# Setup-phase semaphores regrouped by the buffer they guard, with named tile size in the scratch-tensor addressing

A Trainium2 kernel in raw Bass, reviewed for correctness before it was run.

## The reference

~~~python
import numpy as np
import jax
import jax.numpy as jnp
def _softmax(x, axis=-1):
    return jax.nn.softmax(x, axis=axis)
def _gelu(x):
    return jax.nn.gelu(x, approximate=True)
def _silu(x):
    return jax.nn.silu(x)
def _sigmoid(x):
    return jax.nn.sigmoid(x)
def _layernorm(x, axis=-1, eps=1e-5):
    m = jnp.mean(x, axis=axis, keepdims=True)
    v = jnp.var(x, axis=axis, keepdims=True)
    return (x - m) / jnp.sqrt(v + eps)
def _scatter_add(tgt, idx, src, axis=0):
    return tgt.at[idx].add(src)
def _segment_sum(src, seg, n):
    return jax.ops.segment_sum(src, seg, n)
kernel_name = 'mk_conv_seq_d1_conv_nchw32_0fd8ea'
def setup_inputs(seed: int = 0):
    np.random.seed(seed)
    _w = jnp.asarray
    def _rec_inputs():
        import jax
        import jax.numpy as jnp
        _gk = jax.random.key(seed)
        x = -7.109e-05 + 0.9999 * jax.random.normal(jax.random.fold_in(_gk, 1), (8, 32, 512, 512), jnp.float32)
        return x
    x = _rec_inputs()
    def _L0_conv_setup():
        import jax, jax.numpy as jnp
        import numpy as np
        from jax import lax
        B, CIN, COUT, H, W, K, KS = (8, 32, 32, 512, 512, 4, 3)
        EPS = 1e-05
        key = jax.random.key(seed)
        ks = jax.random.split(key, 4)
        x = jax.random.normal(ks[0], (B, CIN, H, W), jnp.float32)
        kernels = jax.random.normal(ks[1], (K, COUT, CIN, KS, KS), jnp.float32) * 0.05
        w_att = jax.random.normal(ks[2], (K, CIN), jnp.float32) * 0.1
        b_att = jax.random.normal(ks[3], (K,), jnp.float32) * 0.01
        gamma = jnp.ones((COUT,), jnp.float32)
        beta = jnp.zeros((COUT,), jnp.float32)
        return {'x': x, 'kernels': kernels, 'w_att': w_att, 'b_att': b_att, 'gamma': gamma, 'beta': beta}
    _L0_conv_all = _L0_conv_setup()
    _L0_conv_in = {k: v for k, v in _L0_conv_all.items() if k in ('kernels', 'w_att', 'b_att', 'gamma', 'beta', )}
    del _L0_conv_all
    return {
        "x": x,
        "L0_conv_kernels": _L0_conv_in["kernels"],
        "L0_conv_w_att": _L0_conv_in["w_att"],
        "L0_conv_b_att": _L0_conv_in["b_att"],
        "L0_conv_gamma": _L0_conv_in["gamma"],
        "L0_conv_beta": _L0_conv_in["beta"],
    }
def reference(x, L0_conv_kernels, L0_conv_w_att, L0_conv_b_att, L0_conv_gamma, L0_conv_beta):
    import jax
    import jax.numpy as jnp
    def _L0_conv_ref(x, kernels, w_att, b_att, gamma, beta):
        import jax, jax.numpy as jnp
        import numpy as np
        from jax import lax
        B, CIN, COUT, H, W, K, KS = (8, 32, 32, 512, 512, 4, 3)
        EPS = 1e-05
        pooled = x.mean(axis=(2, 3))
        att = jax.nn.softmax(pooled @ w_att.T + b_att, axis=1)
        k_comb = jnp.einsum('bk,koiuv->boiuv', att, kernels)
        def conv_one(xi, wi):
            return lax.conv_general_dilated(xi[None], wi, window_strides=(1, 1), padding='SAME', dimension_numbers=('NCHW', 'OIHW', 'NCHW'))[0]
        out = jax.vmap(conv_one)(x, k_comb)
        mean = out.mean(axis=(0, 2, 3))
        var = out.var(axis=(0, 2, 3))
        scale = (gamma * lax.rsqrt(var + EPS))[None, :, None, None]
        out = (out - mean[None, :, None, None]) * scale + beta[None, :, None, None]
        return jnp.maximum(out, 0.0)
    def _gn(v, G=16, eps=1e-5):
        B_, C_, H_, W_ = v.shape
        g = v.reshape(B_, G, C_ // G, H_, W_)
        m = jnp.mean(g, axis=(2, 3, 4), keepdims=True)
        s = jnp.var(g, axis=(2, 3, 4), keepdims=True)
        return ((g - m) / jnp.sqrt(s + eps)).reshape(v.shape)
    def _ln_c(v, eps=1e-6):
        m = jnp.mean(v, axis=1, keepdims=True)
        s = jnp.var(v, axis=1, keepdims=True)
        return (v - m) / jnp.sqrt(s + eps)
    def _ln_t(v, eps=1e-5):
        m = jnp.mean(v, axis=-1, keepdims=True)
        s = jnp.var(v, axis=-1, keepdims=True)
        return (v - m) / jnp.sqrt(s + eps)
    def _to_tokens(v):
        B_, C_, H_, W_ = v.shape
        return v.reshape(B_, C_, H_ * W_).transpose(0, 2, 1)
    def _from_tokens(t, like):
        B_, C_, H_, W_ = like.shape
        return t.transpose(0, 2, 1).reshape(B_, C_, H_, W_)
    x = _L0_conv_ref(x, L0_conv_kernels, L0_conv_w_att, L0_conv_b_att, L0_conv_gamma, L0_conv_beta)
    return x
_drawn_inputs = setup_inputs
def setup_inputs(seed=0):
    import zlib
    import numpy as np
    out = dict(_drawn_inputs(seed))
    spreads = {'L0_conv_gamma': (1.0, 0.2), 'L0_conv_beta': (0.0, 0.1)}
    factors = {'L0_conv_w_att': 56.985, 'L0_conv_b_att': 4.224}
    for name, (base, spread) in spreads.items():
        noise = np.random.default_rng([zlib.crc32(name.encode()), seed]).standard_normal(out[name].shape)
        drawn = base * np.exp(spread * noise) if base else spread * noise
        out[name] = jnp.asarray(drawn.astype(out[name].dtype))
    for name, factor in factors.items():
        out[name] = (out[name] * factor).astype(out[name].dtype)
    return out
~~~

## The kernel before

This version passed the check below.

~~~python
from contextlib import ExitStack
import concourse.bass as bass
from concourse import mybir
ALU = mybir.AluOpType
ACT = mybir.ActivationFunctionType
AX_X = mybir.AxisListType.X
F32 = mybir.dt.float32
F32R = mybir.dt.float32r
P = 128
EPS = 1e-5
def dynamic_conv_batchnorm_relu(
    nc: bass.Bass,
    x: bass.AP,
    kernels: bass.AP,
    w_att: bass.AP,
    b_att: bass.AP,
    gamma: bass.AP,
    beta: bass.AP,
    out: bass.AP,
):
    B, CI, H, W = x.shape
    K, CO, _, KS, _ = kernels.shape
    assert (CI, CO, KS) == (32, 32, 3) and K * CO == P
    TAPS = KS + 1
    X = W // 2
    WIN = 8
    TILES = H // (2 * WIN)
    LOADED = WIN // 2 + 1
    PAIRS = 2
    G = P // CI
    ROW = 2 * (X + 3)
    ODD = X + 3
    FLAT = H * W // P
    BANK = 512
    CHUNKS = TILES * 4
    PIXELS = B * H * W
    RING_OUT = 4
    RING_IN = 8
    assert TILES % 2 == 0 and CI == TILES
    with ExitStack() as ctx:
        def sb(name, shape, dt=F32):
            return ctx.enter_context(nc.sbuf_tensor(name, shape, dt))
        def sem(name):
            return ctx.enter_context(nc.semaphore(name))
        PITCH = CO * 2 * WIN * W + 1024
        raws = [nc.dram_tensor(f"raw_conv{i}", [B // 2 * TILES, PITCH], F32, kind="Internal").ap() for i in range(2)]
        arena = sb("arena", [P, 4, FLAT])
        raw_tile = arena[:, 0:2, :].rearrange("p s (w c) -> p s w c", w=WIN)
        norm_tile = arena[:, :, :].rearrange("p s (j r c f) -> p s f r j c", j=2, r=2, f=2)
        x_tile = sb("x_tile", [P, 2, LOADED, W])
        ahead = sb("ahead", [P, RING_IN - 1, FLAT])
        read_tile = [ahead[:, i, :] for i in range(RING_IN - 1)]
        read_tile += [x_tile[:, 0, :, :].rearrange("p v x -> p (v x)")[:, 0:FLAT]]
        head = sb("head", [P, 2, WIN + 1, ROW], F32R)
        rest = sb("rest", [P, 2, WIN + 1, ROW], F32R)
        w_head = sb("w_head", [P, TAPS, P], F32R)
        w_rest = sb("w_rest", [P, TAPS, P], F32R)
        w_sum = sb("w_sum", [P, TAPS * P])
        w_each = sb("w_each", [P, K, TAPS, CO, 2, 2])
        k_raw = ahead[:, 0, 0:CI * KS * KS].rearrange("p (i u v) -> p i u v", i=CI, u=KS)
        k_rows = ahead[:, 1, 0:2 * KS * P].rearrange("p (r v g i) -> p r v g i", r=2, v=KS, g=G)
        ident = ahead[:, 2, 0:P]
        ones = sb("ones", [P, P])
        same_channel = sb("same_channel", [P, CO, G])
        zeros = sb("zeros", [CI, W])
        sums = sb("sums", [P, CI])
        pooled = sb("pooled", [P, CI])
        watt = sb("watt", [P, K, CI])
        batt = sb("batt", [P, K])
        prod = sb("prod", [P, K, CI])
        logit = sb("logit", [P, K])
        small = sb("small", [P, 4])
        expo = sb("expo", [P, K])
        att = sb("att", [P, K])
        stats = sb("stats", [P, CHUNKS, 6])
        triples = sb("triples", [P, B, 3])
        count = sb("count", [P, 1])
        sample_mv = sb("sample_mv", [P, 2])
        total = sb("total", [P, 2])
        own = sb("own", [P, 4])
        by_channel = sb("by_channel", [P, 8, CO])
        gam = sb("gam", [P, CO])
        bet = sb("bet", [P, CO])
        scale = sb("scale", [P, CO])
        shift = sb("shift", [P, CO])
        ps = ctx.enter_context(nc.psum_tensor("ps", [P, 8, BANK], F32))
        params_loaded = sem("params_loaded")
        kernels_loaded = sem("kernels_loaded")
        first_loaded = [sem(f"first_loaded{i}") for i in range(4)]
        x_loaded = [sem(f"x_loaded{i}") for i in range(2)]
        pool_loaded = [sem(f"pool_loaded{i}") for i in range(2)]
        raw_written = [sem(f"raw_written{i}") for i in range(2)]
        read_loaded = [sem(f"read_loaded{i}") for i in range(RING_IN)]
        out_written = [sem(f"out_written{i}") for i in range(RING_OUT)]
        pool_summed = sem("pool_summed")
        zeros_set = sem("zeros_set")
        consts_set = sem("consts_set")
        sel_cleared = sem("sel_cleared")
        k_rows_set = sem("k_rows_set")
        taps_turned = sem("taps_turned")
        w_each_done = sem("w_each_done")
        pool_total = sem("pool_total")
        pool_total_read = sem("pool_total_read")
        logits_ready = sem("logits_ready")
        exp_ready = sem("exp_ready")
        w_sum_chain = sem("w_sum_chain")
        w_head_ready = sem("w_head_ready")
        w_rest_ready = sem("w_rest_ready")
        att_chain = sem("att_chain")
        head_ready = sem("head_ready")
        rest_ready = sem("rest_ready")
        odd_head_low_ready = sem("odd_head_low_ready")
        odd_head_up_ready = sem("odd_head_up_ready")
        odd_rest_ready = sem("odd_rest_ready")
        pair_done = sem("pair_done")
        raw_copied = sem("raw_copied")
        stats_done = sem("stats_done")
        aggr_done = sem("aggr_done")
        fin_chain = sem("fin_chain")
        mean_ready = sem("mean_ready")
        var_ready = sem("var_ready")
        dev_ready = sem("dev_ready")
        meansum_ready = sem("meansum_ready")
        varsum_ready = sem("varsum_ready")
        sqrt_ready = sem("sqrt_ready")
        scale_ready = sem("scale_ready")
        normalised = sem("normalised")
        ATT_STEPS = 4
        W_SUM_STEPS = 2 + K
        def tiles_of_sample(eng, b, step):
            step(b, 0, 0)
            step(b, 1, 1)
            with eng.Fori(1, TILES // 2 - 1) as j:
                step(b, 2 * j, 0)
                step(b, 2 * j + 1, 1)
            step(b, TILES - 2, 0)
            step(b, TILES - 1, 1)
        def all_samples(eng, sample):
            sample(0, 0)
            with eng.Fori(1, B // 2) as b:
                sample(b, 0)
            with eng.Fori(B // 2, B - 1) as b:
                sample(b, 1)
            sample(B - 1, 1)
        def fixed(v):
            return isinstance(v, int)
        def pooled_beside(t, slot):
            if fixed(t) and t < 2:
                return [(2 * t, 0), (2 * t + 1, 1)]
            if fixed(t) and t >= TILES - 2:
                return []
            return [(t + 2, slot)]
        block = ctx.enter_context(nc.Block())
        @block.sync
        def _(sp):
            sp.dma_start(k_raw[:, :, :, :], kernels.rearrange("k o i u v -> (k o) i u v")).then_inc(kernels_loaded, 16)
            def load_channel(b, c, slot, signal):
                src = x[bass.ds(b, 1), bass.ds(c, 1), :, :].rearrange("b c (p h) w -> (b c p) (h w)", p=P)
                sp.dma_start(arena[:, slot, :], src).then_inc(signal, 16)
            for c in range(4):
                load_channel(0, c, c, first_loaded[c])
            sp.dma_start(watt[:, :, :], w_att.partition_broadcast(P)).then_inc(params_loaded, 16)
            sp.dma_start(batt[:, :], b_att.partition_broadcast(P)).then_inc(params_loaded, 16)
            sp.dma_start(gam[:, :], gamma.partition_broadcast(P)).then_inc(params_loaded, 16)
            sp.dma_start(bet[:, :], beta.partition_broadcast(P)).then_inc(params_loaded, 16)
            def load_x(b, t, slot):
                top, bottom = fixed(t) and t == 0, fixed(t) and t == TILES - 1
                for g in range(G):
                    cuts = [(0, LOADED if g < 2 else LOADED - 1)]
                    if bottom and g == 1:
                        cuts = [(0, LOADED - 1), (LOADED - 1, LOADED)]
                    if not bottom and g == 0:
                        cuts = [(0, 1), (1, LOADED)]
                    for v0, v1 in cuts:
                        dst = x_tile[g * CI:(g + 1) * CI, slot, v0:v1, :]
                        if (top and g == 0 and v0 == 0) or (bottom and g == 1 and v0 == LOADED - 1):
                            src = zeros[:, :].unsqueeze(1)
                        else:
                            at = 2 * WIN * t + 4 * v0 - (4 if g == 0 else 0)
                            src = x[bass.ds(b, 1), :, bass.ds(at, 4 * (v1 - v0)), :]
                            src = src.rearrange("b c (v o) x -> (b c) v o x", o=4)[:, :, (g - 1) % 4, :]
                        sp.dma_start(dst, src).then_inc(x_loaded[slot], 16)
            with sp.Fori(1, CI // 4) as u:
                for s in range(4):
                    sp.wait_ge(pool_summed, 4 * u + s - 3)
                    load_channel(0, 4 * u + s, s, first_loaded[s])
            def tile(b, t, slot, channels):
                n = TILES * b + t
                if fixed(n) and n == 0:
                    sp.wait_ge(zeros_set, 2)
                if not fixed(n) or n >= 2:
                    sp.wait_ge(rest_ready, n - 1)
                load_x(b, t, slot)
                if fixed(b) and b == B - 1:
                    return
                for c, s in channels:
                    sp.wait_ge(pool_summed, CI * (b + 1) + c - 1)
                    load_channel(b + 1, c, 2 + s, pool_loaded[s])
            def sample(b, i):
                tile(b, 0, 0, [])
                tile(b, 1, 1, [(0, 0), (1, 1)])
                tile(b, 2, 0, [(2, 0), (3, 1)])
                with sp.Fori(1, TILES // 2 - 2) as j:
                    tile(b, 2 * j + 1, 1, [(2 * j + 2, 0)])
                    tile(b, 2 * j + 2, 0, [(2 * j + 3, 1)])
                tile(b, TILES - 3, 1, [(CI - 2, 0)])
                tile(b, TILES - 2, 0, [(CI - 1, 1)])
                tile(b, TILES - 1, 1, [])
            all_samples(sp, sample)
            def read(b, c, slot, i):
                tiles = raws[i][bass.ds(TILES * (b - i * B // 2), TILES), 0:PITCH - 1024]
                tiles = tiles.rearrange("t (o q w x) -> t o q w x", o=CO, q=G, w=WIN)
                for jb in range(G):
                    src = tiles[:, bass.ds(c, 1), :, 2 * jb:2 * jb + 2, :].rearrange("t o q j x -> (t o) q (j x)")
                    dst = read_tile[slot][jb:P:G, :].rearrange("p (q x) -> p q x", q=G)
                    sp.dma_start(dst, src).then_inc(read_loaded[slot], 16)
            def write(b, c, slot):
                dst = out[bass.ds(b, 1), bass.ds(c, 1), :, :].rearrange("b c (p r) x -> (b c p) (r x)", p=P)
                slot = slot % RING_OUT
                sp.dma_start(dst, arena[:, slot, :]).then_inc(out_written[slot], 16)
            for s in range(2):
                sp.wait_ge(raw_written[s], 16 * TILES // 2)
            for s in range(RING_IN):
                if s == RING_IN - 1:
                    sp.wait_ge(rest_ready, B * TILES)
                read(0, s, s, 0)
            for s in range(2):
                sp.wait_ge(raw_written[s], 16 * B * TILES // 2)
            def ring(b, u, next_b, next_u, i):
                for s in range(RING_IN):
                    sp.wait_ge(normalised, 2 * (CO * b + RING_IN * u + s) + 2)
                    if next_b is not None:
                        read(next_b, RING_IN * next_u + s, s, i)
                    write(b, RING_IN * u + s, s)
            def channels(b, i):
                with sp.Fori(0, CO // RING_IN - 1) as u:
                    ring(b, u, b, u + 1, i)
            LAST_U = CO // RING_IN - 1
            for i in range(2):
                with sp.Fori(i * B // 2, (i + 1) * B // 2 - 1) as b:
                    channels(b, i)
                    ring(b, LAST_U, b + 1, 0, i)
                b = (i + 1) * B // 2 - 1
                channels(b, i)
                if i == 0:
                    ring(b, LAST_U, b + 1, 0, 1)
                else:
                    ring(b, LAST_U, None, None, 1)
            for s in range(RING_OUT):
                sp.wait_ge(out_written[s], 16 * B * CO // RING_OUT)
        @block.gpsimd
        def _(pool):
            nc.gpsimd.memset(zeros[:, :], 0.0).then_inc(zeros_set, 1)
            nc.gpsimd.memset(x_tile[2 * CI:P, :, LOADED - 1, :], 0.0).then_inc(zeros_set, 1)
            pool.wait_ge(zeros_set, 2)
            nc.gpsimd.memset(ident[:, :], 0.0).then_inc(sel_cleared, 1)
            nc.gpsimd.memset(same_channel[:, :, :], 0.0).then_inc(sel_cleared, 1)
            nc.gpsimd.memset(ones[:, :], 1.0).then_inc(consts_set, 1)
            pool.wait_ge(sel_cleared, 2)
            nc.gpsimd.affine_select(out=ident[:, :], in_=ident[:, :], compare_op=ALU.not_equal, fill=1.0,
                                    base=0, pattern=[[-1, P]], channel_multiplier=1).then_inc(consts_set, 1)
            for off in range(G):
                pool.wait_ge(sel_cleared, 2 + off)
                nc.gpsimd.affine_select(out=same_channel[:, :, :], in_=same_channel[:, :, :],
                                        compare_op=ALU.not_equal, fill=1.0 / G, base=-off,
                                        pattern=[[-G, CO], [0, G]],
                                        channel_multiplier=1).then_inc(sel_cleared, 1)
        def split_view(t, slot):
            return t[:, slot, 0:WIN + 1:2, :].rearrange("p w (f c) -> p w f c", f=2)[:, :, :, 0:X]
        def x_view(slot):
            return x_tile[:, slot, :, :].rearrange("p w (c f) -> p w f c", f=2)
        def upper_of_odd(t, slot):
            return t[2 * CI:P, slot, 1:WIN:2, :], t[0:2 * CI, slot, 2:WIN + 1:2, :].bitcast(F32)
        def lower_of_odd(t, slot):
            return t[0:2 * CI, slot, 1:WIN:2, :], t[2 * CI:P, slot, 0:WIN:2, :].bitcast(F32)
        @block.scalar
        def _(act):
            def sum_channel(c, slot):
                nc.scalar.activation(arena[:, slot, :], arena[:, slot, :], ACT.Copy,
                                     accum_out=sums[:, bass.ds(c, 1)]).then_inc(pool_summed, 1)
            def sum_next(b, c, s):
                act.wait_ge(pool_loaded[s], 8 * (CI * (b - 1) + c - s) + 16)
                sum_channel(c, 2 + s)
            def exponentials(b):
                act.wait_ge(logits_ready, b + 1)
                nc.scalar.activation(expo[:, :], logit[:, :], ACT.Exp, bias=small[:, 0:1],
                                     accum_out=small[:, 1:2]).then_inc(exp_ready, 1)
            def split_head(b, t, slot):
                act.wait_ge(x_loaded[slot], 40 * (TILES * b + t - slot) + 80)
                nc.scalar.activation(split_view(head, slot), x_view(slot), ACT.Copy).then_inc(head_ready, 1)
            def split_w_head(b):
                act.wait_ge(w_sum_chain, W_SUM_STEPS * (b + 1))
                if not fixed(b) or b > 0:
                    act.wait_ge(pair_done, PAIRS * TILES * b)
                nc.scalar.activation(w_head[:, :, :].rearrange("p s m -> p (s m)"), w_sum[:, :],
                                     ACT.Copy).then_inc(w_head_ready, 1)
            def copy_head(n, slot):
                act.wait_ge(head_ready, n + 1)
                to, of = lower_of_odd(head, slot)
                nc.scalar.activation(to, of, ACT.Copy).then_inc(odd_head_low_ready, 1)
            def copy_pair(n, half, slot):
                act.wait_ge(pair_done, PAIRS * n + half + 1)
                bank = 4 * slot + 2 * half
                nc.scalar.activation(raw_tile[:, slot, 4 * half:4 * half + 4, :].rearrange("p w c -> p (w c)"),
                                     ps[:, bank:bank + 2, :].rearrange("p a n -> p (a n)"),
                                     ACT.Copy).then_inc(raw_copied, 1)
            def write_raw(n, slot, i):
                act.wait_ge(raw_copied, PAIRS * n + PAIRS)
                dst = raws[i][bass.ds(n - i * B // 2 * TILES, 1), 0:PITCH - 1024].rearrange("n (p x) -> (n p) x", p=P)
                act.dma_start(dst, raw_tile[:, slot, :, :].rearrange("p w x -> p (w x)")).then_inc(raw_written[slot], 16)
            with act.Fori(0, CI // 4) as u:
                for s in range(4):
                    act.wait_ge(first_loaded[s], 16 * u + 16)
                    sum_channel(4 * u + s, s)
            exponentials(0)
            act.wait_ge(zeros_set, 2)
            split_head(0, 0, 0)
            split_w_head(0)
            copy_head(0, 0)
            def step(b, t, slot, i):
                n = TILES * b + t
                other = 1 - slot
                if not (fixed(t) and t == 0):
                    copy_pair(n - 1, 1, other)
                    write_raw(n - 1, other, i)
                last = fixed(n) and n == B * TILES - 1
                if not last:
                    if fixed(t) and t == TILES - 1:
                        split_head(b + 1, 0, other)
                    else:
                        split_head(b, t + 1, other)
                    copy_head(n + 1, other)
                pool_next(b, t, slot)
                if not fixed(n) or n >= 2:
                    act.wait_ge(raw_written[slot], 8 * (n - slot))
                    act.wait_ge(stats_done, PAIRS * n - 2)
                copy_pair(n, 0, slot)
                if fixed(t) and t == TILES - 1:
                    if not (fixed(b) and b == B - 1):
                        split_w_head(b + 1)
                    copy_pair(n, 1, slot)
                    write_raw(n, slot, i)
            def pool_next(b, t, slot):
                if fixed(b) and b == B - 1:
                    return
                if fixed(t) and t == 0:
                    act.wait_ge(pool_total, b + 1)
                for c, s in pooled_beside(t, slot):
                    sum_next(b + 1, c, s)
                if fixed(t) and t == TILES - 2:
                    exponentials(b + 1)
            all_samples(act, lambda b, i: tiles_of_sample(act, b, lambda b, t, slot: step(b, t, slot, i)))
            act.wait_ge(varsum_ready, 1)
            nc.scalar.activation(by_channel[:, 2, :], by_channel[:, 1, :], ACT.Sqrt).then_inc(sqrt_ready, 1)
            act.wait_ge(scale_ready, 1)
            def normalise(b, u, first=False):
                for s in range(RING_IN):
                    act.wait_ge(read_loaded[s], 64 * (CO // RING_IN * b + u) + 64)
                    so = s % RING_OUT
                    if not first or s >= RING_OUT:
                        act.wait_ge(out_written[so], 16 * (CO // RING_OUT * b + RING_IN // RING_OUT * u + s // RING_OUT))
                    elif s < 2:
                        act.wait_ge(raw_written[s], 16 * B * TILES // 2)
                    c = bass.ds(RING_IN * u + s, 1)
                    source = read_tile[s].rearrange("p (r f j x) -> p f r j x", r=2, f=2, j=2)
                    for f in range(2):
                        nc.scalar.activation(norm_tile[:, so, f, :, :, :], source[:, f, :, :, :], ACT.Relu,
                                             bias=shift[:, c], scale=scale[:, c]).then_inc(normalised, 1)
            normalise(0, 0, first=True)
            with act.Fori(1, CO // RING_IN) as u:
                normalise(0, u)
            with act.Fori(1, B) as b:
                with act.Fori(0, CO // RING_IN) as u:
                    normalise(b, u)
        @block.vector
        def _(dve):
            for t in (head, rest):
                pads = t[:, :, :, :].rearrange("p s w (f c) -> p (s w) f c", f=2)[:, :, :, X:]
                nc.vector.memset(pads.bitcast(F32), 0.0).then_inc(k_rows_set, 1)
            nc.vector.memset(w_each[:, :, :, :, :, :], 0.0).then_inc(k_rows_set, 1)
            nc.vector.memset(k_rows[:, :, :, :, :], 0.0).then_inc(k_rows_set, 1)
            nc.vector.memset(triples[:, :, :], float(H * W // G)).then_inc(k_rows_set, 1)
            dve.wait_ge(kernels_loaded, 16)
            dve.wait_ge(k_rows_set, 4)
            for ro in range(2):
                nc.vector.tensor_copy(k_rows[:, ro, :, ro:ro + KS, :],
                                      k_raw[:, :, :, :].rearrange("p i u v -> p v u i")).then_inc(k_rows_set, 1)
            dve.wait_ge(taps_turned, 1)
            for ro in range(2):
                for dx in range(KS):
                    i = ro * KS + dx
                    turned = ps[:, i // 4, (i % 4) * P:(i % 4 + 1) * P].rearrange("p (k o) -> p k o", k=K)
                    for f in range(2):
                        last = nc.vector.tensor_copy(w_each[:, :, dx + f, :, ro, f], turned)
            last.then_inc(w_each_done, 1)
            def attention(b):
                k0 = ATT_STEPS * b
                dve.wait_ge(pool_total, b + 1)
                nc.vector.tensor_scalar(pooled[:, :], ps[:, 3, 0:CI], 1.0 / (H * W), None,
                                        ALU.mult).then_inc(pool_total_read, 1)
                dve.wait_ge(pool_total_read, b + 1)
                nc.vector.tensor_tensor(prod[:, :, :], watt[:, :, :],
                                        pooled[:, :].unsqueeze(1).to_broadcast([P, K, CI]),
                                        ALU.mult).then_inc(att_chain, 1)
                dve.wait_ge(att_chain, k0 + 1)
                nc.vector.tensor_reduce(logit[:, :], prod[:, :, :], AX_X, ALU.add).then_inc(att_chain, 1)
                dve.wait_ge(att_chain, k0 + 2)
                nc.vector.tensor_tensor(logit[:, :], logit[:, :], batt[:, :], ALU.add).then_inc(att_chain, 1)
                dve.wait_ge(att_chain, k0 + 3)
                nc.vector.tensor_reduce(small[:, 2:3], logit[:, :], AX_X, ALU.max).then_inc(att_chain, 1)
                dve.wait_ge(att_chain, k0 + 4)
                nc.vector.tensor_scalar(small[:, 0:1], small[:, 2:3], -1.0, None, ALU.mult).then_inc(logits_ready, 1)
            def combine(b):
                k0 = W_SUM_STEPS * b
                dve.wait_ge(exp_ready, b + 1)
                nc.vector.reciprocal(small[:, 3:4], small[:, 1:2]).then_inc(w_sum_chain, 1)
                dve.wait_ge(w_sum_chain, k0 + 1)
                nc.vector.tensor_scalar(att[:, :], expo[:, :], small[:, 3:4], None, ALU.mult).then_inc(w_sum_chain, 1)
                for k in range(K):
                    one = w_each[:, k, :, :, :, :].rearrange("p s o r f -> p (s o r f)")
                    dve.wait_ge(w_sum_chain, k0 + 2 + k)
                    if k == 0:
                        last = nc.vector.tensor_scalar(w_sum[:, :], one, att[:, 0:1], None, ALU.mult)
                    else:
                        last = nc.vector.scalar_tensor_tensor(out=w_sum[:, :], in0=one, scalar=att[:, k:k + 1],
                                                              in1=w_sum[:, :], op0=ALU.mult, op1=ALU.add)
                    last.then_inc(w_sum_chain, 1)
            def split_w_rest(b):
                dve.wait_ge(w_head_ready, b + 1)
                nc.vector.tensor_tensor(w_rest[:, :, :].rearrange("p s m -> p (s m)"), w_sum[:, :],
                                        w_head[:, :, :].rearrange("p s m -> p (s m)").bitcast(F32),
                                        ALU.subtract).then_inc(w_rest_ready, 1)
            def split_rest(n, slot):
                dve.wait_ge(head_ready, n + 1)
                nc.vector.tensor_tensor(split_view(rest, slot), x_view(slot), split_view(head, slot).bitcast(F32),
                                        ALU.subtract).then_inc(rest_ready, 1)
            def copy_odd(n, slot):
                to, of = upper_of_odd(head, slot)
                nc.vector.tensor_copy(to, of).then_inc(odd_head_up_ready, 1)
                dve.wait_ge(rest_ready, n + 1)
                for half in (lower_of_odd, upper_of_odd):
                    to, of = half(rest, slot)
                    nc.vector.tensor_copy(to, of).then_inc(odd_rest_ready, 1)
            def pair_stats(n, t, half, slot):
                dve.wait_ge(raw_copied, PAIRS * n + half + 1)
                for a in range(2):
                    last = nc.vector.bn_stats(stats[:, bass.ds(4 * t + 2 * half + a, 1), :].rearrange("p o s -> p (o s)"),
                                              raw_tile[:, slot, 4 * half + 2 * a:4 * half + 2 * a + 2, :]
                                              .rearrange("p w c -> p (w c)"))
                last.then_inc(stats_done, 1)
            def tile_stats(n, t, slot):
                for half in range(PAIRS):
                    pair_stats(n, t, half, slot)
            def aggregate(b):
                dve.wait_ge(stats_done, PAIRS * TILES * (b + 1))
                nc.vector.memset(count[:, :], float(H * W // G))
                nc.vector.bn_aggr(sample_mv[:, :], stats[:, :, :].rearrange("p c s -> p (c s)")).then_inc(aggr_done, 1)
                dve.wait_ge(aggr_done, 3 * b + 1)
                one = triples[:, bass.ds(b, 1), :].rearrange("p o s -> p (o s)")
                nc.vector.tensor_copy(one[:, 1:2], sample_mv[:, 0:1]).then_inc(aggr_done, 1)
                nc.vector.tensor_scalar(one[:, 2:3], sample_mv[:, 1:2], float(H * W // G), None,
                                        ALU.mult).then_inc(aggr_done, 1)
                dve.wait_ge(aggr_done, 3 * b + 3)
            dve.wait_ge(params_loaded, 16 * 4)
            attention(0)
            combine(0)
            split_rest(0, 0)
            split_w_rest(0)
            copy_odd(0, 0)
            def step(b, t, slot):
                n = TILES * b + t
                other = 1 - slot
                last_sample = fixed(b) and b == B - 1
                final = fixed(t) and t == TILES - 1
                makes_kernel = fixed(t) and t == TILES - 2 and not last_sample
                if makes_kernel:
                    attention(b + 1)
                if not (final and last_sample):
                    split_rest(n + 1, other)
                    copy_odd(n + 1, other)
                if makes_kernel:
                    combine(b + 1)
                if final and not last_sample:
                    split_w_rest(b + 1)
                if not (fixed(t) and t == 0):
                    tile_stats(n - 1, t - 1, other)
                elif not (fixed(b) and b == 0):
                    tile_stats(n - 1, TILES - 1, other)
                    aggregate(b - 1)
            all_samples(dve, lambda b, i: tiles_of_sample(dve, b, step))
            tile_stats(B * TILES - 1, TILES - 1, 1)
            aggregate(B - 1)
            chain = [0]
            def link(ins):
                chain[0] += 1
                ins.then_inc(fin_chain, 1)
                dve.wait_ge(fin_chain, chain[0])
            nc.vector.bn_aggr(total[:, :], triples[:, :, :].rearrange("p b s -> p (b s)")).then_inc(mean_ready, 1)
            dve.wait_ge(meansum_ready, 1)
            link(nc.vector.tensor_copy(own[:, 0:1], ps[:, 0, 0:1]))
            link(nc.vector.tensor_tensor(own[:, 1:2], total[:, 0:1], own[:, 0:1], ALU.subtract))
            link(nc.vector.tensor_tensor(own[:, 2:3], own[:, 1:2], own[:, 1:2], ALU.mult))
            link(nc.vector.tensor_tensor(own[:, 3:4], own[:, 2:3], total[:, 1:2], ALU.add))
            quarter = same_channel[:, :, 0]
            link(nc.vector.tensor_scalar(by_channel[:, 3, :], quarter, own[:, 3:4], None, ALU.mult))
            nc.vector.tensor_scalar(by_channel[:, 4, :], quarter, total[:, 0:1], None, ALU.mult).then_inc(dev_ready, 1)
            dve.wait_ge(var_ready, 1)
            nc.vector.tensor_scalar(by_channel[:, 1, :], ps[:, 1, 0:CO], EPS, None, ALU.add).then_inc(varsum_ready, 1)
            link(nc.vector.tensor_copy(by_channel[:, 0, :], ps[:, 1, CO:2 * CO]))
            dve.wait_ge(sqrt_ready, 1)
            mean, var, root, rstd, square, product, factor, sharp = (by_channel[:, i, :] for i in range(8))
            link(nc.vector.reciprocal(rstd, root))
            link(nc.vector.tensor_tensor(square, rstd, rstd, ALU.mult))
            link(nc.vector.tensor_tensor(product, square, var, ALU.mult))
            link(nc.vector.tensor_scalar(factor, product, -0.5, 1.5, ALU.mult, ALU.add))
            link(nc.vector.tensor_tensor(sharp, factor, rstd, ALU.mult))
            link(nc.vector.tensor_tensor(scale[:, :], sharp, gam[:, :], ALU.mult))
            link(nc.vector.tensor_tensor(square, scale[:, :], mean, ALU.mult))
            nc.vector.tensor_tensor(shift[:, :], bet[:, :], square, ALU.subtract).then_inc(scale_ready, 1)
        @block.tensor
        def _(pe):
            pe.wait_ge(k_rows_set, 7)
            pe.wait_ge(consts_set, 2)
            for ro in range(2):
                for dx in range(KS):
                    i = ro * KS + dx
                    rows = k_rows[:, ro, dx, :, :].rearrange("p g i -> p (g i)")
                    last = nc.tensor.matmul(ps[:, i // 4, (i % 4) * P:(i % 4 + 1) * P], rows, ident[:, :],
                                            start=True, stop=True)
            last.then_inc(taps_turned, 1)
            def total_pool(b):
                pe.wait_ge(pool_summed, CI * (b + 1))
                nc.tensor.matmul(ps[:, 3, 0:CI], ones[:, :], sums[:, :], start=True, stop=True).then_inc(pool_total, 1)
            total_pool(0)
            def step(b, t, slot):
                n = TILES * b + t
                if not fixed(n) or n >= 2:
                    pe.wait_ge(raw_copied, PAIRS * n - 2)
                if fixed(t) and t == 0:
                    pe.wait_ge(w_head_ready, b + 1)
                pools = fixed(t) and t == TILES - 2 and not (fixed(b) and b == B - 1)
                pe.wait_ge(odd_head_low_ready, n + 1)
                pe.wait_ge(odd_head_up_ready, n + 1)
                for bank in range(4):
                    if bank == 1 and pools:
                        total_pool(b + 1)
                    if bank == 3 and pools:
                        pe.wait_ge(pool_total_read, b + 2)
                    for i, (w, part) in enumerate(((w_head, head), (w_rest, head), (w_head, rest))):
                        if i == 1 and bank == 0 and fixed(t) and t == 0:
                            pe.wait_ge(w_rest_ready, b + 1)
                        if i == 2 and bank == 0:
                            pe.wait_ge(odd_rest_ready, 2 * n + 2)
                        for s in range(TAPS):
                            at = (ODD - 1, 0, ODD, 1)[s]
                            last = nc.tensor.matmul(ps[:, 4 * slot + bank, :], w[:, s, :],
                                                    part[:, slot, 2 * bank:2 * bank + 2, at:at + X],
                                                    start=(i == 0 and s == 0), stop=(i == 2 and s == TAPS - 1))
                    if bank % 2:
                        last.then_inc(pair_done, 1)
            all_samples(pe, lambda b, i: tiles_of_sample(pe, b, step))
            pe.wait_ge(sel_cleared, 6)
            pe.wait_ge(mean_ready, 1)
            pe.wait_ge(raw_copied, PAIRS * B * TILES)
            sel = same_channel[:, :, :].rearrange("p c g -> p (c g)")
            nc.tensor.matmul(ps[:, 0, 0:1], sel, total[:, 0:1], start=True, stop=True).then_inc(meansum_ready, 1)
            pe.wait_ge(dev_ready, 1)
            nc.tensor.matmul(ps[:, 1, 0:2 * CO], ones[:, :], by_channel[:, 3:5, :], start=True,
                             stop=True).then_inc(var_ready, 1)
_INS = ['x', 'L0_conv_kernels', 'L0_conv_w_att', 'L0_conv_b_att', 'L0_conv_gamma', 'L0_conv_beta']
def kernel(**inputs):
    import numpy as _np
    import concourse.bacc as _bacc
    from concourse import mybir as _mybir
    from concourse.bass_utils import run_bass_kernel_spmd as _run
    nc = _bacc.Bacc("TRN2", target_bir_lowering=False, num_devices=1)
    arrays, args = {}, []
    for name in _INS:
        a = _np.ascontiguousarray(inputs[name])
        arrays[f"in_{name}_dram"] = a
        args.append(nc.dram_tensor(f"in_{name}_dram", a.shape, _mybir.dt.from_np(a.dtype), kind="ExternalInput").ap())
    shape = inputs['x'].shape[:1] + (inputs['L0_conv_kernels'].shape[1],) + inputs['x'].shape[2:]
    args.append(nc.dram_tensor("out_dram", shape, _mybir.dt.float32, kind="ExternalOutput").ap())
    dynamic_conv_batchnorm_relu(nc, *args)
    r = _run(nc, [arrays], core_ids=[0])
    return r.results[0]["out_dram"]
~~~

## The change

The change gives each setup semaphore one meaning. `consts_set` covers `ones` and `ident`, `same_channel_set` covers the channel selector, `k_rows_set` covers only the kernel rows, and a new `buffers_set` covers the vector engine's other memsets. `w_each_done`, which was raised but never waited on, becomes an explicit wait before the first kernel combination. The repeated `PITCH - 1024` becomes `TILE_ELEMENTS`, and the unused `PIXELS` goes away.

~~~diff
--- before.py
+++ after.py
@@ -32,18 +32,18 @@
     ODD = X + 3
     FLAT = H * W // P
     BANK = 512
     CHUNKS = TILES * 4
-    PIXELS = B * H * W
     RING_OUT = 4
     RING_IN = 8
     assert TILES % 2 == 0 and CI == TILES
     with ExitStack() as ctx:
         def sb(name, shape, dt=F32):
             return ctx.enter_context(nc.sbuf_tensor(name, shape, dt))
         def sem(name):
             return ctx.enter_context(nc.semaphore(name))
-        PITCH = CO * 2 * WIN * W + 1024
+        TILE_ELEMENTS = CO * 2 * WIN * W
+        PITCH = TILE_ELEMENTS + 1024
         raws = [nc.dram_tensor(f"raw_conv{i}", [B // 2 * TILES, PITCH], F32, kind="Internal").ap() for i in range(2)]
         arena = sb("arena", [P, 4, FLAT])
         raw_tile = arena[:, 0:2, :].rearrange("p s (w c) -> p s w c", w=WIN)
         norm_tile = arena[:, :, :].rearrange("p s (j r c f) -> p s f r j c", j=2, r=2, f=2)
@@ -94,9 +94,10 @@
         out_written = [sem(f"out_written{i}") for i in range(RING_OUT)]
         pool_summed = sem("pool_summed")
         zeros_set = sem("zeros_set")
         consts_set = sem("consts_set")
-        sel_cleared = sem("sel_cleared")
+        same_channel_set = sem("same_channel_set")
+        buffers_set = sem("buffers_set")
         k_rows_set = sem("k_rows_set")
         taps_turned = sem("taps_turned")
         w_each_done = sem("w_each_done")
         pool_total = sem("pool_total")
@@ -207,9 +208,9 @@
                 tile(b, TILES - 2, 0, [(CI - 1, 1)])
                 tile(b, TILES - 1, 1, [])
             all_samples(sp, sample)
             def read(b, c, slot, i):
-                tiles = raws[i][bass.ds(TILES * (b - i * B // 2), TILES), 0:PITCH - 1024]
+                tiles = raws[i][bass.ds(TILES * (b - i * B // 2), TILES), 0:TILE_ELEMENTS]
                 tiles = tiles.rearrange("t (o q w x) -> t o q w x", o=CO, q=G, w=WIN)
                 for jb in range(G):
                     src = tiles[:, bass.ds(c, 1), :, 2 * jb:2 * jb + 2, :].rearrange("t o q j x -> (t o) q (j x)")
                     dst = read_tile[slot][jb:P:G, :].rearrange("p (q x) -> p q x", q=G)
@@ -252,20 +253,20 @@
         def _(pool):
             nc.gpsimd.memset(zeros[:, :], 0.0).then_inc(zeros_set, 1)
             nc.gpsimd.memset(x_tile[2 * CI:P, :, LOADED - 1, :], 0.0).then_inc(zeros_set, 1)
             pool.wait_ge(zeros_set, 2)
-            nc.gpsimd.memset(ident[:, :], 0.0).then_inc(sel_cleared, 1)
-            nc.gpsimd.memset(same_channel[:, :, :], 0.0).then_inc(sel_cleared, 1)
             nc.gpsimd.memset(ones[:, :], 1.0).then_inc(consts_set, 1)
-            pool.wait_ge(sel_cleared, 2)
+            nc.gpsimd.memset(ident[:, :], 0.0).then_inc(consts_set, 1)
+            nc.gpsimd.memset(same_channel[:, :, :], 0.0).then_inc(same_channel_set, 1)
+            pool.wait_ge(consts_set, 2)
             nc.gpsimd.affine_select(out=ident[:, :], in_=ident[:, :], compare_op=ALU.not_equal, fill=1.0,
                                     base=0, pattern=[[-1, P]], channel_multiplier=1).then_inc(consts_set, 1)
             for off in range(G):
-                pool.wait_ge(sel_cleared, 2 + off)
+                pool.wait_ge(same_channel_set, 1 + off)
                 nc.gpsimd.affine_select(out=same_channel[:, :, :], in_=same_channel[:, :, :],
                                         compare_op=ALU.not_equal, fill=1.0 / G, base=-off,
                                         pattern=[[-G, CO], [0, G]],
-                                        channel_multiplier=1).then_inc(sel_cleared, 1)
+                                        channel_multiplier=1).then_inc(same_channel_set, 1)
         def split_view(t, slot):
             return t[:, slot, 0:WIN + 1:2, :].rearrange("p w (f c) -> p w f c", f=2)[:, :, :, 0:X]
         def x_view(slot):
             return x_tile[:, slot, :, :].rearrange("p w (c f) -> p w f c", f=2)
@@ -305,9 +306,9 @@
                                      ps[:, bank:bank + 2, :].rearrange("p a n -> p (a n)"),
                                      ACT.Copy).then_inc(raw_copied, 1)
             def write_raw(n, slot, i):
                 act.wait_ge(raw_copied, PAIRS * n + PAIRS)
-                dst = raws[i][bass.ds(n - i * B // 2 * TILES, 1), 0:PITCH - 1024].rearrange("n (p x) -> (n p) x", p=P)
+                dst = raws[i][bass.ds(n - i * B // 2 * TILES, 1), 0:TILE_ELEMENTS].rearrange("n (p x) -> (n p) x", p=P)
                 act.dma_start(dst, raw_tile[:, slot, :, :].rearrange("p w x -> p (w x)")).then_inc(raw_written[slot], 16)
             with act.Fori(0, CI // 4) as u:
                 for s in range(4):
                     act.wait_ge(first_loaded[s], 16 * u + 16)
@@ -375,18 +376,19 @@
         @block.vector
         def _(dve):
             for t in (head, rest):
                 pads = t[:, :, :, :].rearrange("p s w (f c) -> p (s w) f c", f=2)[:, :, :, X:]
-                nc.vector.memset(pads.bitcast(F32), 0.0).then_inc(k_rows_set, 1)
-            nc.vector.memset(w_each[:, :, :, :, :, :], 0.0).then_inc(k_rows_set, 1)
+                nc.vector.memset(pads.bitcast(F32), 0.0).then_inc(buffers_set, 1)
+            nc.vector.memset(w_each[:, :, :, :, :, :], 0.0).then_inc(buffers_set, 1)
             nc.vector.memset(k_rows[:, :, :, :, :], 0.0).then_inc(k_rows_set, 1)
-            nc.vector.memset(triples[:, :, :], float(H * W // G)).then_inc(k_rows_set, 1)
+            nc.vector.memset(triples[:, :, :], float(H * W // G)).then_inc(buffers_set, 1)
             dve.wait_ge(kernels_loaded, 16)
-            dve.wait_ge(k_rows_set, 4)
+            dve.wait_ge(k_rows_set, 1)
             for ro in range(2):
                 nc.vector.tensor_copy(k_rows[:, ro, :, ro:ro + KS, :],
                                       k_raw[:, :, :, :].rearrange("p i u v -> p v u i")).then_inc(k_rows_set, 1)
             dve.wait_ge(taps_turned, 1)
+            dve.wait_ge(buffers_set, 4)
             for ro in range(2):
                 for dx in range(KS):
                     i = ro * KS + dx
                     turned = ps[:, i // 4, (i % 4) * P:(i % 4 + 1) * P].rearrange("p (k o) -> p k o", k=K)
@@ -415,8 +417,10 @@
                 dve.wait_ge(exp_ready, b + 1)
                 nc.vector.reciprocal(small[:, 3:4], small[:, 1:2]).then_inc(w_sum_chain, 1)
                 dve.wait_ge(w_sum_chain, k0 + 1)
                 nc.vector.tensor_scalar(att[:, :], expo[:, :], small[:, 3:4], None, ALU.mult).then_inc(w_sum_chain, 1)
+                if fixed(b) and b == 0:
+                    dve.wait_ge(w_each_done, 1)
                 for k in range(K):
                     one = w_each[:, k, :, :, :, :].rearrange("p s o r f -> p (s o r f)")
                     dve.wait_ge(w_sum_chain, k0 + 2 + k)
                     if k == 0:
@@ -518,10 +522,10 @@
             link(nc.vector.tensor_tensor(square, scale[:, :], mean, ALU.mult))
             nc.vector.tensor_tensor(shift[:, :], bet[:, :], square, ALU.subtract).then_inc(scale_ready, 1)
         @block.tensor
         def _(pe):
-            pe.wait_ge(k_rows_set, 7)
-            pe.wait_ge(consts_set, 2)
+            pe.wait_ge(k_rows_set, 3)
+            pe.wait_ge(consts_set, 3)
             for ro in range(2):
                 for dx in range(KS):
                     i = ro * KS + dx
                     rows = k_rows[:, ro, dx, :, :].rearrange("p g i -> p (g i)")
@@ -558,9 +562,9 @@
                                                     start=(i == 0 and s == 0), stop=(i == 2 and s == TAPS - 1))
                     if bank % 2:
                         last.then_inc(pair_done, 1)
             all_samples(pe, lambda b, i: tiles_of_sample(pe, b, step))
-            pe.wait_ge(sel_cleared, 6)
+            pe.wait_ge(same_channel_set, 1 + G)
             pe.wait_ge(mean_ready, 1)
             pe.wait_ge(raw_copied, PAIRS * B * TILES)
             sel = same_channel[:, :, :].rearrange("p c g -> p (c g)")
             nc.tensor.matmul(ps[:, 0, 0:1], sel, total[:, 0:1], start=True, stop=True).then_inc(meansum_ready, 1)
~~~

## The check

The check is the build for the chip, then a run in the instruction-level simulator with its race detector on. The run must end, and the outputs must be finite and agree with the reference within bounds. The ways it can end:

A. it passes
B. a data race: two accesses to the same memory (SBUF, PSUM or DRAM) that nothing orders, a PSUM bank conflict among them
C. a semaphore race: a wait that different increments can meet, or an increment or clear that is not ordered with a wait and can change what the wait sees
D. deadlock or hang: instructions wait on each other for ever, whether the build finds the cycle, the simulator stops, or the run times out
E. NaN or inf turns up in an output or on the way
F. wrong values: finite, but they differ from the reference by more than the check allows
G. a read of memory that was never written or still holds another tile's data, or an access out of bounds
H. the build refuses the kernel: no space, an operand or instruction that the hardware rules do not allow, or a check of the builder such as low-precision accumulation
I. the chip stops the program with an error

## The review, before the run

The arithmetic of the convolution, the rings and the batch-norm tail is untouched. The risk lies in the setup counts and in orderings that the old shared semaphores gave for free.

**Pool constants.** `ones` and `ident` memsets raise `consts_set` to 2, and `pool.wait_ge(consts_set, 2)` needs exactly those two. The only other increment is the `affine_select` on `ident`, issued after that wait, which makes 3. PE's `pe.wait_ge(consts_set, 3)` therefore covers `ident` for the tap matmuls and `ones` for `total_pool(0)`. No other increment can stand in.

**Selector.** The memset makes `same_channel_set` 1. The four selects wait for 1, 2, 3, 4 and leave 5. PE waits for `1 + G`, with `G = 128 // 32 = 4`, so 5 is reachable and exact. DVE's read of `quarter` follows `meansum_ready`, which PE raises after that wait.

**Kernel rows.** The `k_rows` memset makes `k_rows_set` 1, and DVE waits for 1 before the two `tensor_copy` instructions, which make 2 and 3. The wait on `kernels_loaded` still guards `k_raw`. PE waits for 3, so all of `k_rows` is written before the matmuls read it. DVE reaches `taps_turned` only after issuing both copies, so no cycle forms.

**Other memsets.** The two pad memsets, `w_each` and `triples` give `buffers_set` four increments. `dve.wait_ge(buffers_set, 4)` stands before the first copy into `w_each`, so memset and copies are ordered. Only the `k_rows` copies run before that wait, and they touch none of these buffers. `triples` is written again only in `aggregate`, much later.

**Pads of `head` and `rest`, the place deserving least trust.** PE used to wait for `k_rows_set` 7, which also covered the pads; 3 no longer names them.
- PE first reads `head` after `pe.wait_ge(odd_head_up_ready, n + 1)`. DVE raises that in `copy_odd`, after its `buffers_set` wait.
- PE reads `rest` only after `odd_rest_ready`, also raised later on DVE.
- ACT's `copy_head(0, 0)` reads and writes whole rows, pads included. It follows `split_w_head(0)`, which waits for `w_sum_chain` 6 from DVE's `combine(0)`.
- ACT's earlier `split_head(0, 0, 0)` writes only columns `0:X` of each half, and follows `exponentials(0)`, which waits for `logits_ready`. DVE raises that after the `buffers_set` wait too.

Every cross-engine user therefore stays behind the memsets.

**`w_each_done`.** The last of the twelve copies raises it once. `if fixed(b) and b == 0` holds for the direct call `combine(0)`, so the wait is emitted once, after its producer in DVE's program. Later calls inherit the order. A single increment for twelve copies leans on in-order completion on DVE; `last.then_inc(stats_done, 1)` already relies on that for two `bn_stats` in the passing version.

**PSUM.** The taps use banks 0 and 1, and `total_pool(0)` uses bank 3. The first convolution write waits for `w_head_ready`, which follows `combine(0)` and so the DVE reads of `turned`. Nothing here moved.

**Scratch tensor.** `TILE_ELEMENTS` is 32·2·8·512 = 262144 and `PITCH` is 263168, as before. Both slices become `0:TILE_ELEMENTS`, the same range, so `read` and `write_raw` address the same bytes.

**Names and limits.** Every use of `sel_cleared` is replaced and `PIXELS` had no reader. One semaphore is added to under 60, against the 256 on the core, of which some are reserved. SBUF and PSUM allocations are unchanged.

**Aliased `ahead` slots.** `k_raw`, `k_rows` and `ident` are overwritten by `read` only after convolution tiles reach `raw_written`, far behind `taps_turned`.

**Numerics and uninitialised reads.** The same memsets and fills run with the same values; only the Pool order of `ones`, `ident` and `same_channel` differs, and they share no bytes.

Chances: A 95%, B 2%, C 1%, D 0.5%, E 0.2%, F 0.5%, G 0.3%, H 0.4%, I 0.1%.

Forecast: A

## The result

The version passed the check.

## An earlier try

An earlier version of this change failed with a data race:

~~~text
RaceCondition: Serialization hazard (Pool instruction with Q7 core 0 writing SBUF partitions 64-79 then Pool instruction with Q7 core 4 writing SBUF partitions 64-79): the earlier instruction is Pool instruction #6 and engine Pool is only synchronized with Pool instructions through #4 when the current instruction issues; two Q7 cores both reading, or both writing, the same 16 SBUF partitions at the same time can corrupt data and hang the Pool engine (seen on trn2 hardware). Make the Pool engine wait for the earlier instruction's completion before it issues the current one.
Earlier instruction:
I-3027 :  PL Memset out=[dt.float32@x_tile_set+329728:[[5120, 64], [2560, 2], [1, 512]]] mode=Const constant=0  update:S[zeros_set]++1
Current instruction:
I-3028 :  PL Memset out=[dt.float32@ones_set:[[128, 128], [1, 128]]] mode=Const constant=1065353216  update:S[consts_set]++1
~~~

From that version to this one:

~~~diff
--- before.py
+++ after.py
@@ -253,6 +253,7 @@
         def _(pool):
             nc.gpsimd.memset(zeros[:, :], 0.0).then_inc(zeros_set, 1)
             nc.gpsimd.memset(x_tile[2 * CI:P, :, LOADED - 1, :], 0.0).then_inc(zeros_set, 1)
+            pool.wait_ge(zeros_set, 2)
             nc.gpsimd.memset(ones[:, :], 1.0).then_inc(consts_set, 1)
             nc.gpsimd.memset(ident[:, :], 0.0).then_inc(consts_set, 1)
             nc.gpsimd.memset(same_channel[:, :, :], 0.0).then_inc(same_channel_set, 1)
~~~

## Which parts matter

Each of these was run through the same check:

- the change without its part at lines 379 to 389 (from `nc.vector.memset(pads.bitcast(F32), 0.0).then_inc(k_rows_set, 1)`) of the kernel before: failed with a data race ("RaceCondition: Single-core race (core 0) / READ(ahead) without proper synchronization with prior op WRITE(ahead) which is DVE instruction #4, but this READ is only synchronized with DVE instructions through #3. / Prior Instruction I-4259 : DVE Memset out=[dt.float32@ahead_set+2048:[[14336, 128], [1, 768]]] mode=Const constant=0  update:S[k_rows_set]++1")

## Why

The change redistributes setup increments over semaphores, so each wait must match the instructions now behind its name. Two shown failures locate two sensitive places.

**Pool, between two memsets of different start partition.** The second memset writes `x_tile[2 * CI:P, ...]`, which starts at partition 64. The next, `nc.gpsimd.memset(ones[:, :], 1.0)`, starts at partition 0 and spans all 128. `pool.wait_ge(zeros_set, 2)`, which stands in the kernel before as well, stands between them and needs both earlier memsets, the only two increments of `zeros_set`.

The earlier try lacked that line and failed. The message puts Q7 core 0 on partitions 64-79 for the `x_tile` memset and core 4 on the same partitions for `ones`. The tensors share no byte, and the hazard is still reported. According to the Trainium skill's GPSIMD Engine Reference, successive Pool instructions do not act as a barrier between the cores.

After the wait, the memsets of `ones`, `ident` and `same_channel` all start at partition 0 and span 128, so they divide over the cores alike. `consts_set` 2 then orders the fill of `ident`, and `same_channel_set` 1 + `off` orders each select.

**`k_rows`, written by DVE and read by PE.** One memset and two copies now raise `k_rows_set` to exactly 3, and `pe.wait_ge(k_rows_set, 3)` needs all of them.

In the run without the DVE part, the memsets of `head`, `rest` and `w_each` raise the same semaphore first. The value 3 then arrives before the `k_rows` memset, which is DVE instruction #4. The report agrees: the write to `ahead` at 2048, 768 elements per partition, is slot 1 with 2·3·128 elements. That is `k_rows`. The reader is synchronized only through #3. The reader's instruction is not printed; PE's wait for 3 fits it. So PE's wait for 3 on `k_rows_set` holds only together with the regrouped increments.

**`ident` on PE.** `pe.wait_ge(consts_set, 3)` counts the memsets of `ones` and `ident` and then the `affine_select`. That last increment cannot come before the first two, because Pool waits for 2 before issuing it. Leaving this wait at 2 would let PE read `ident` before the fill; not run.

**Pads, `w_each`, `triples`.** `dve.wait_ge(buffers_set, 4)` covers exactly four memsets before the first copy into `w_each`. PE reads `head` and `rest` only after semaphores raised later in DVE's program.

**Selector at the end.** One memset and `G` = 4 selects give 5, and PE waits for `1 + G`.

**What is not settled.** The kernel before passed without any wait on `w_each_done`. In `combine(0)` the wait on `w_sum_chain` already follows a DVE instruction issued after the twelve copies. The new wait may therefore be redundant for this check; removing it was not run. The same holds for `buffers_set` 4: `taps_turned` already depends on `k_rows` copies issued after all five memsets, but a version without only that wait was not run.

`TILE_ELEMENTS` gives the same ranges as `PITCH - 1024`, and `PIXELS` had no reader, so neither can alter the result.

## On a chip

No run on a chip is shown, so the pass settles neither timing nor behaviour there. The hazard that `pool.wait_ge(zeros_set, 2)` closes is described by the tool message as seen on trn2 hardware, where it can corrupt data and hang the Pool engine. How far the chip's numbers agree with the simulator's rests on nothing shown.

## The review in hindsight

The forecast was right. The step that carried most was the count on `k_rows_set`: one memset plus two copies makes 3, and PE waits for 3. The run without the DVE part shows that this count is sensitive.

The review has one gap. It never names `pool.wait_ge(zeros_set, 2)`, the line whose absence failed the earlier try; the change shown keeps that line from the kernel before. It closes the Pool reordering with "they share no bytes". The conclusion holds for those three tensors, whose memsets all start at partition 0 and span 128, but the reason is not a sufficient test on Pool: `x_tile` and `ones` share no byte either, yet the earlier try was rejected. The test also needed is whether two Pool instructions with no completion wait between them put different cores on the same partitions. The code shows it: the memset of `x_tile[2 * CI:P, ...]` starts at partition 64, while the memset of `ones` that now follows starts at 0.

The place it trusted least, the pads, was traced soundly but is not where either shown failure occurred.

## What to carry to other kernels

When setup semaphores are split or regrouped, recount every wait against the exact instructions that now raise it: a threshold that suits the new grouping can be met too early by the old one. On Pool, also compare the start partitions and spans of instructions that have no completion wait between them, adjacent or not; the tool message names two cores both reading the same partitions as well as both writing them. Two memsets of unrelated tensors need a completion wait between them if different Q7 cores write the same partitions, so a wait that seems to guard no data may be required.
